# A change to a kernel

A Trainium2 kernel in Tile for eight cores. Each change is traced through the code before it is run; then its result is given, and at the end why.

## The inputs

From the reference program:

~~~python
kernel_name = 'mk_prb_d1_jaxref_r8_a6505d'
~~~

The reference program's inputs, by name, type and shape, before any split over the cores:

~~~text
L0_attn_x: bfloat16 [2, 2048, 128]
L0_attn_Wq: bfloat16 [128, 128]
L0_attn_Wk: bfloat16 [128, 128]
L0_attn_Wv: bfloat16 [128, 128]
L0_attn_Wo: bfloat16 [128, 128]
L0_attn_Wf: bfloat16 [16, 128]
L0_attn_delta: bfloat16 [16]
L0_attn_norm_weight: bfloat16 [128]
L0_ffn_Wr: bfloat16 [8, 128]
L0_ffn_W1: bfloat16 [8, 512, 128]
L0_ffn_W2: bfloat16 [8, 128, 512]
L0_ffn_W3: bfloat16 [8, 512, 128]
~~~

## The kernel

This version passes the check below.

~~~python
import numpy as np
import ml_dtypes
from concourse import mybir, bass
AF = mybir.ActivationFunctionType
ALU = mybir.AluOpType
AX = mybir.AxisListType
F32, BF, F16 = mybir.dt.float32, mybir.dt.bfloat16, mybir.dt.float16
ACT = mybir.EngineType.Activation
ALLC = [list(range(8))]
def input_shard_spec():
    e8 = ("core_a", "core_b", "hbm")
    return {
        "L0_attn_x": ("core_a", ("core_b", "hbm"), None),
        "L0_ffn_W1": (e8, None, None),
        "L0_ffn_W2": (e8, None, None),
        "L0_ffn_W3": (e8, None, None),
    }
def _tables():
    p = np.arange(128)
    c = np.arange(128)
    i = np.arange(32)
    same = (p[:, None] // 32) == (c[None] // 32)
    b = {}
    b["SU"] = same & (p[:, None] > c[None])
    b["TRI"] = same & (p[:, None] <= c[None])
    b["triS"] = (p[:, None] < c[None])
    b["BD"] = (p[:, None] // 8 == c[None] // 8)
    b["BM"] = ((p % 32 // 8)[:, None] == (i // 8)[None])
    b["NEG"] = np.where(i[None] < (p % 32)[:, None], -30000.0, 0.0)
    b["code"] = np.tile(8.0 - np.arange(1, 8), 4)[None].repeat(128, 0)
    b["M16"] = np.repeat((p % 32)[:, None] <= i[None], 16, axis=1)
    off, o, tabs = {}, 0, []
    for t in (b,):
        o = 0
        for k, v in t.items():
            off[k] = (len(tabs), o, o + v.shape[1])
            o += v.shape[1]
        tabs.append(np.concatenate([np.asarray(v, np.float32) for v in t.values()], 1).astype(ml_dtypes.bfloat16))
    g = np.zeros((8, 128, 8), np.float32)
    for r in range(8):
        for q in range(8):
            g[r, :, q] = float(q // 4 == r // 4 and q < r)
    return tabs, off, g
class _Sched:
    LAT = {"PE": 240, "DVE": 140, "ACT": 160, "POOL": 140, "SP": 100, "DMA": 0}
    def __init__(self, banks):
        self.ops, self.wr, self.banks = [], {}, banks
    def op(self, eng, fn, r=(), w=(), ps=(), t0=0, lat=None, pri=0, after=()):
        eng = eng if isinstance(eng, dict) else dict([eng])
        i = len(self.ops)
        deps = set(after)
        for k in r:
            deps |= set(self.wr[k])
        for k in w:
            self.wr.setdefault(k, []).append(i)
        self.ops.append(dict(i=i, eng=eng, fn=fn, deps=deps, ps=tuple(ps), t0=t0, lat=lat, pri=pri))
        return i
    def run(self):
        ops = self.ops
        succ = [[] for _ in ops]
        for o in ops:
            for d in o["deps"]:
                succ[d].append(o["i"])
        rank = [0] * len(ops)
        for o in reversed(ops):
            d = min(o["eng"].values())
            rank[o["i"]] = o["pri"] + d + max([rank[k] + 100 for k in succ[o["i"]]], default=0)
        users = {}
        for o in ops:
            for p in o["ps"]:
                users.setdefault(p, set()).add(o["i"])
        free = {}
        bank = [0.0] * self.banks
        held = {}
        start, end, eng_of = {}, {}, {}
        left = {o["i"]: len(o["deps"]) for o in ops}
        todo = {o["i"] for o in ops if not o["deps"]}
        order = []
        while todo:
            best = None
            for i in todo:
                o = ops[i]
                need = [p for p in o["ps"] if p not in held]
                avail = sorted(bank)
                if len(need) > len(avail):
                    continue
                tb = avail[len(need) - 1] if need else 0
                for e, d in o["eng"].items():
                    t = max(free.get(e, 0), o["t0"], tb)
                    for k in o["deps"]:
                        l = ops[k]["lat"]
                        if l is None:
                            l = self.LAT[eng_of[k]]
                        if e == "PE" and eng_of[k] == "PE":
                            l = 0
                        t = max(t, end[k] + l)
                    key = (t, -rank[i], t + d, i)
                    if best is None or key < best[0]:
                        best = (key, i, e, t, d, need)
            assert best is not None, "no bank"
            _, i, e, t, d, need = best
            todo.discard(i)
            o = ops[i]
            start[i], end[i], eng_of[i] = t, t + d, e
            free[e] = t + d
            for p in need:
                bank.sort()
                bank.pop(0)
                held[p] = True
            for p in o["ps"]:
                users[p].discard(i)
                held[p] = max(held[p] if held[p] is not True else 0, t + d + 100)
                if not users[p]:
                    bank.append(held[p])
            order.append((t, i))
            for k in succ[i]:
                left[k] -= 1
                if not left[k]:
                    todo.add(k)
        assert len(order) == len(ops)
        for _, i in sorted(order):
            ops[i]["fn"](eng_of[i])
        return max(end.values()), start, end, eng_of
def kernel(tc, ins, outs):
    nc = tc.nc
    out = outs[0]
    x = ins["L0_attn_x"]
    tabs, off, gt = _tables()
    tbd = nc.inline_tensor(tabs[0], name="ctab_b")
    gtd = nc.inline_tensor(gt, name="ctab_g")
    def act_set(k):
        return nc.scalar.add_instruction(mybir.InstLoadActFuncSet(
            name=nc.get_next_instruction_name(), act_func_set_id=k, engine=ACT, ins=[], outs=[]))
    with (
        tc.sbuf_pool(name="wrk", bufs=1) as wp,
        tc.psum_pool(name="mm", bufs=8) as pm,
        tc.manual_schedule(),
    ):
        sc_ = _Sched(8)
        op = sc_.op
        ENG = {"DVE": nc.vector, "ACT": nc.scalar, "POOL": nc.gpsimd, "PE": nc.tensor, "SP": nc.sync}
        pst = {}
        def ps(name, shape=(128, 512), dt=F32):
            if name not in pst:
                pst[name] = pm.tile(list(shape), dt, name="mmt", tag="mm")
            return pst[name]
        def sb(name, shape, dt=BF):
            return wp.tile(list(shape), dt, name=name)
        def V(n, k=1.0):
            return ("DVE", 62 + n * 1.042 * k)
        def cp(e, o, i):
            (nc.scalar.copy if e == "ACT" else ENG[e].tensor_copy)(o, i)
        def evac(n):
            return {"ACT": 52 + n * 0.833, "DVE": 65 + n * 1.042}
        def mmc(n, cnt=1):
            return ("PE", cnt * max(n / 2.2 + 3, 27))
        xm = sb("xm", [128, 4, 128])
        w1n, w3n = sb("w1n", [128, 4, 128]), sb("w3n", [128, 4, 128])
        w2n = sb("w2n", [128, 512])
        wa = sb("wa", [128, 4, 128])
        wr, wf = sb("wr", [8, 128]), sb("wf", [16, 128])
        ctb = sb("ctb", [128, tabs[0].shape[1]])
        drow, nw = sb("drow", [1, 16]), sb("nw", [128, 1])
        gate = sb("gate", [128, 8], F32)
        def load(name, dst, src, t):
            op(("SP", 20), lambda e: nc.sync.dma_start(out=dst, in_=src), w=[name], t0=0, lat=t, pri=10 ** 6)
        load("xm", xm[:], x[0].rearrange("(p c) d -> p c d", c=4), 2650)
        load("w1n", w1n[:], ins["L0_ffn_W1"][0].rearrange("(p f) d -> p f d", f=4), 3000)
        load("w3n", w3n[:], ins["L0_ffn_W3"][0].rearrange("(p f) d -> p f d", f=4), 3400)
        load("w2n", w2n[:], ins["L0_ffn_W2"][0], 3750)
        load("wa2", wa[:, 2], ins["L0_attn_Wv"][:, :], 4000)
        load("wa1", wa[:, 1], ins["L0_attn_Wk"][:, :], 4350)
        load("ctb", ctb[:], tbd[:, :], 5300)
        load("wa0", wa[:, 0], ins["L0_attn_Wq"][:, :], 5500)
        load("wa3", wa[:, 3], ins["L0_attn_Wo"][:, :], 5900)
        def ldgate(e):
            pid = nc.sync.partition_id()
            nc.sync.dma_start(out=gate[:], in_=gtd[bass.ds(pid, 1)].rearrange("o p r -> (o p) r"))
        op(("SP", 20), ldgate, w=["gate"], lat=6500, pri=10 ** 6)
        def C(k):
            t, a, b = off[k]
            return ctb[:, a:b]
        op(("ACT", 1283), lambda e: act_set(6), w=["set6"], pri=10 ** 6)
        ident = sb("ident", [128, 128])
        ones = sb("ones", [128, 128])
        zrow = sb("zrow", [128, 512])
        op(("DVE", 150), lambda e: nc.vector.memset(ones[:], 1.0), w=["ones"], pri=10 ** 6)
        op(("DVE", 200), lambda e: nc.vector.memset(zrow[:], 0.0), w=["zrow"], pri=10 ** 6)
        op(("POOL", 250), lambda e: nc.gpsimd.affine_select(ident[:], ones[:], pattern=[[1, 128]], base=0, channel_multiplier=-1, compare_op=ALU.is_equal, fill=0.0), r=["ones"], w=["ident"], pri=10 ** 6)
        for n, d, s_ in (("wr", wr[:], ins["L0_ffn_Wr"][:, :]), ("wf", wf[:], ins["L0_attn_Wf"][:, :]),
                         ("drow", drow[:], ins["L0_attn_delta"][:].rearrange("(o h) -> o h", o=1)),
                         ("nw", nw[:], ins["L0_attn_norm_weight"][:].rearrange("(p o) -> p o", o=1))):
            op(("POOL", 500), lambda e, d=d, s_=s_: nc.gpsimd.dma_start(out=d, in_=s_), w=[n], lat=1700, pri=10 ** 5)
        def ms(name, t, v, d, eng="DVE", pri=5000):
            op((eng, d), lambda e: ENG[e].memset(t, v), w=[name], pri=pri)
        ohp = sb("ohp", [128, 49])
        ms("ohp0", ohp[:], 0.0, 60)
        ab = sb("ab", [128, 32, 16], F32)
        ms("ab0", ab[:, :, 0:1], 0.0, 45)
        z16 = sb("z16", [128, 16], F32)
        ms("z16", z16[:], 0.0, 30)
        apb = sb("apb", [128, 16])
        ms("apb0", apb[:, 0:1], 1.0, 20)
        ab8 = sb("ab8", [128, 32, 8], F32)
        ms("ab80", ab8[:, :, 0:1], 0.0, 45)
        vs = sb("vs", [128, 4, 4, 128])
        ms("vs0", vs[:], 0.0, 600)
        vb = sb("vb", [128, 16, 4, 4, 8])
        ms("vb0", vb[:], 0.0, 600)
        wkx = sb("wkx", [128, 4, 4, 4, 8])
        ms("wkx0", wkx[:], 0.0, 200)
        Wb = sb("Wb", [128, 128, 16])
        ms("Wb0", Wb[:], 0.0, 1735, "POOL", 0)
        iot = sb("iot", [128, 896], F16)
        op(("POOL", 820), lambda e: nc.gpsimd.iota(iot[:], pattern=[[1, 896]], base=0, channel_multiplier=0, allow_small_or_imprecise_dtypes=True), w=["iot"])
        negp = sb("negp", [128, 1], F16)
        op(("POOL", 100), lambda e: nc.gpsimd.iota(negp[:], pattern=[[0, 1]], base=0, channel_multiplier=-1, allow_small_or_imprecise_dtypes=True), w=["negp"])
        id16 = sb("id16", [128, 128], F16)
        op(("POOL", 230), lambda e: nc.gpsimd.tensor_copy(id16[:], ident[:]), r=["ident"], w=["id16"])
        for k in range(5):
            op(("PE", 430), lambda e, k=k: nc.tensor.matmul(ps("warm")[:], lhsT=zrow[:, 0:128], rhs=zrow[:], start=True, stop=True), r=["zrow"], w=[f"warm{k}"], ps=["warm"], pri=10 ** 6 - k)
        xT = sb("xT", [128, 4, 128])
        op(("PE", 430), lambda e: [nc.tensor.transpose(ps("xT", (128, 4, 128), BF)[:, c], xm[:, c], ident[:]) for c in range(4)], r=["xm", "ident"], w=["xTp"], ps=["xT"])
        op(evac(512), lambda e: cp(e, xT[:], ps("xT")[:]), r=["xTp"], w=["xT"], ps=["xT"])
        st6 = sb("st6", [128, 4, 6], F32)
        mv = sb("mv", [128, 4, 2], F32)
        for c in range(4):
            op(("DVE", 202), lambda e, c=c: nc.vector.bn_stats(st6[:, c], xm[:, c]), r=["xm"], w=[f"st{c}"])
        for c in range(4):
            op(("DVE", 75), lambda e, c=c: nc.vector.bn_aggr(mv[:, c], st6[:, c]), r=[f"st{c}"], w=["mv"])
        rstd = sb("rstd", [128, 4], F32)
        rs1 = sb("rs1", [128, 4], F32)
        rs2 = sb("rs2", [128, 4], F32)
        op(("DVE", 70), lambda e: nc.vector.tensor_scalar(rs1[:], mv[:, :, 1], 1e-5, None, op0=ALU.add), r=["mv"], w=["rs1"])
        op(("ACT", 97), lambda e: nc.scalar.activation(rs2[:], rs1[:], AF.Ln), r=["rs1", "set6"], w=["rs2"])
        op(("ACT", 97), lambda e: nc.scalar.activation(rstd[:], rs2[:], AF.Exp, scale=-0.5), r=["rs2"], w=["rstd"])
        wm1, wm2 = sb("wm1", [8, 1], F32), sb("wm2", [8, 1], F32)
        wrc, whi, wlo = sb("wrc", [8, 128], F32), sb("whi", [8, 128]), sb("wlo", [8, 128])
        op(V(128), lambda e: nc.vector.tensor_reduce(wm1[:], wr[:], axis=AX.X, op=ALU.add), r=["wr"], w=["wm1"])
        op(V(1), lambda e: nc.vector.tensor_scalar(wm2[:], wm1[:], 1.0 / 128.0, None, op0=ALU.mult), r=["wm1"], w=["wm2"])
        op(V(128), lambda e: nc.vector.tensor_scalar(wrc[:], wr[:], wm2[:], None, op0=ALU.subtract), r=["wm2"], w=["wrc"])
        op(V(64), lambda e: nc.vector.tensor_copy(whi[:], wrc[:]), r=["wrc"], w=["whi"])
        op(V(128), lambda e: nc.vector.tensor_tensor(wlo[:], wrc[:], whi[:], op=ALU.subtract), r=["wrc", "whi"], w=["wlo"])
        wsT = sb("wsT", [128, 32])
        wfT = wsT[:, 0:16]
        def t_ws(e):
            t = ps("ws", (128, 32), BF)
            nc.tensor.transpose(t[:, 0:16], wf[:], ident[0:16, 0:16])
            nc.tensor.transpose(t[:, 16:24], whi[:], ident[0:8, 0:8])
            nc.tensor.transpose(t[:, 24:32], wlo[:], ident[0:8, 0:8])
        op(("PE", 200), t_ws, r=["wf", "whi", "wlo", "ident"], w=["wsp"], ps=["ws"])
        op(evac(32), lambda e: cp(e, wsT[:], ps("ws")[:]), r=["wsp"], w=["wsT"], ps=["ws"])
        wown = sb("wown", [128, 4, 384])
        wall = sb("wall", [128, 4, 8, 384])
        def t_w(f):
            def go(e):
                t = ps(f"tw{f}", (128, 3, 128), BF)
                nc.tensor.transpose(t[:, 0], w1n[:, f], ident[:])
                nc.tensor.transpose(t[:, 1], w3n[:, f], ident[:])
                nc.tensor.transpose(t[:, 2], w2n[:].rearrange("d (p f) -> d f p", f=4)[:, f], ident[:])
            return go
        for f in range(4):
            op(("PE", 320), t_w(f), r=["w1n", "w3n", "w2n", "ident"], w=[f"tw{f}"], ps=[f"tw{f}"], pri=8000 if f == 0 else 0)
            op({"ACT": 371, "DVE": 330}, lambda e, f=f: cp(e, wown[:, f].rearrange("p (k c) -> p k c", k=3), ps(f"tw{f}")[:]), r=[f"tw{f}"], w=[f"wown{f}"], ps=[f"tw{f}"], pri=8000 if f == 0 else 0)
        colw = tc.collective(replica_groups=ALLC, shared_outs=[wall[:]], sems=4)
        st = {}
        def bcw(f):
            def go(e):
                if f == 0:
                    st["cw"] = colw.__enter__()
                cc = st["cw"]
                inc = cc.remote_dma_broadcast_einops(wall[:, f], wown[:, f], remote_sem=cc.sems[f], repeat="R p c -> S p R c")
                cc.wait_inc(cc.sems[f], inc, acquire=[wall[:, f]])
                if f == 3:
                    colw.__exit__(None, None, None)
            return go
        for f in range(4):
            op(("POOL", 80), bcw(f), r=[f"wown{f}"] + ([f"bc{f-1}"] if f else []), w=[f"bc{f}"], lat=0, pri=10 ** 5 - f)
            op(("DMA", 2250), lambda e: None, r=[f"bc{f}"], w=[f"wall{f}"], lat=1300 if f == 0 else 500, t0=0)
        xn = sb("xn", [128, 4, 128])
        xnT = sb("xnT", [128, 512])
        for c in range(4):
            op(V(128, 1.2), lambda e, c=c: nc.vector.tensor_scalar(xn[:, c], xm[:, c], mv[:, c, 0:1], rstd[:, c:c + 1], op0=ALU.subtract, op1=ALU.mult), r=["mv", "rstd", "xm"], w=[f"xn{c}"])
            op(("PE", 107), lambda e, c=c: nc.tensor.transpose(ps(f"xnT{c//2}", (128, 2, 128), BF)[:, c % 2], xn[:, c], ident[:]), r=[f"xn{c}"], w=[f"xnTp{c//2}"], ps=[f"xnT{c//2}"])
        for k in range(2):
            op(evac(256), lambda e, k=k: cp(e, xnT[:].rearrange("d (p c) -> d c p", c=4)[:, 2 * k:2 * k + 2], ps(f"xnT{k}")[:]), r=[f"xnTp{k}"], w=["xnT"], ps=[f"xnT{k}"])
        xns = ["xn0", "xn1", "xn2", "xn3"]
        waT = sb("waT", [128, 3, 128])
        nwf = sb("nwf", [128, 1], F32)
        woT = sb("woT", [128, 128])
        wvf = sb("wvf", [128, 4, 36])
        for k in range(4):
            op(("PE", 107), lambda e, k=k: nc.tensor.transpose(ps(f"wa{k}", (128, 128), BF)[:], wa[:, k], ident[:]), r=[f"wa{k}", "ident"], w=[f"waTp{k}"], ps=[f"wa{k}"])
        op(evac(128), lambda e: cp(e, wvf[:, :, 0:32].rearrange("d h (r v) -> d h r v", r=4), ps("wa2")[:].rearrange("d (r h v) -> d h r v", r=4, h=4)), r=["waTp2"], w=["wvf"], ps=["wa2"])
        op(evac(16), lambda e: cp(e, wvf[:, :, 32:36], wfT.rearrange("d (r h) -> d h r", r=4)), r=["wsT"], w=["wvf"])
        for k in (1, 2, 0):
            op(evac(128), lambda e, k=k: cp(e, waT[:, k], ps(f"wa{k}")[:]), r=[f"waTp{k}"], w=[f"waT{k}"], ps=[f"wa{k}"])
        op(V(1), lambda e: nc.vector.tensor_copy(nwf[:], nw[:]), r=["nw"], w=["nwf"])
        op(V(128), lambda e: nc.vector.tensor_scalar(woT[:], ps("wa3")[:], nwf[:], None, op0=ALU.mult), r=["waTp3", "nwf"], w=["woT"], ps=["wa3"])
        for h in range(4):
            op(("POOL", 150), lambda e, h=h: nc.gpsimd.tensor_copy(wkx[:, h, :, h], waT[:, 1].rearrange("d (r h v) -> d h r v", r=4, h=4)[:, h]), r=["waT1", "wkx0"], w=["wkx"])
        dl = sb("dl", [128, 20], F32)
        def t_dl(e):
            t = ps("dl", (128, 20))
            nc.tensor.matmul(t[:, 0:16], lhsT=ones[0:1, :], rhs=drow[:], start=True, stop=True, skip_group_check=True)
            for h in range(4):
                nc.tensor.matmul(t[32 * h:32 * h + 32, 16:20], lhsT=ones[0:1, 0:32], rhs=drow[:].rearrange("o (r h) -> o h r", h=4)[:, h],
                                 start=True, stop=True, skip_group_check=True)
        op(("PE", 300), t_dl, r=["ones", "drow"], w=["dlp"], ps=["dl"])
        op(V(20), lambda e: nc.vector.tensor_copy(dl[:], ps("dl")[:]), r=["dlp"], w=["dl"], ps=["dl"])
        op(("PE", 120), lambda e: [nc.tensor.matmul(ps("zn", (128, 4, 16))[:, c], lhsT=xnT[:, 128 * c:128 * c + 128], rhs=wfT, start=True, stop=True) for c in range(4)],
           r=["xnT", "wsT"], w=["znp"], ps=["zn"])
        for k in range(2):
            op(("PE", 32 * 30 + 100), lambda e, k=k: [nc.tensor.matmul(ps(f"vz{k}", (128, 8, 36))[32 * h:32 * h + 32, s], lhsT=xnT[:, 256 * k + 32 * s:256 * k + 32 * s + 32], rhs=wvf[:, h], start=True, stop=True, skip_group_check=True)
                                                for s in range(8) for h in range(4)], r=["xnT", "wvf"], w=[f"vzp{k}"], ps=[f"vz{k}"])
        z = sb("z", [128, 128], F32)
        op(V(64), lambda e: nc.vector.tensor_tensor(z[:, 64:128].rearrange("p (c h) -> p c h", c=4), ps("zn")[:], dl[:, 0:16].unsqueeze(1).to_broadcast([128, 4, 16]), op=ALU.add), r=["znp", "dl"], w=["z"], ps=["zn"])
        for k in range(2):
            op(V(32), lambda e, k=k: nc.vector.tensor_tensor(z[:, 32 * k:32 * k + 32].rearrange("p (s r) -> p s r", r=4), ps(f"vz{k}")[:, :, 32:36], dl[:, 16:20].unsqueeze(1).to_broadcast([128, 8, 4]), op=ALU.add), r=[f"vzp{k}", "dl"], w=["z"], ps=[f"vz{k}"])
        la, lb, lc = sb("la", [128, 128], F32), sb("lb", [128, 128], F32), sb("lc", [128, 128], F32)
        op(("ACT", 200), lambda e: nc.scalar.activation(la[:], z[:], AF.Abs), r=["z"], w=["la"])
        op(("ACT", 200), lambda e: nc.scalar.activation(lb[:], la[:], AF.Exp, scale=-1.0), r=["la"], w=["lb"])
        op(("ACT", 200), lambda e: nc.scalar.activation(lc[:], lb[:], AF.Ln, bias=1.0), r=["lb"], w=["lc"])
        lf = sb("lf", [128, 128])
        op(V(128), lambda e: nc.vector.scalar_tensor_tensor(lf[:], z[:], 0.0, lc[:], op0=ALU.min, op1=ALU.subtract), r=["lc", "z"], w=["lf"])
        vc = sb("vc", [128, 16, 4, 8])
        for k in range(2):
            op(evac(256), lambda e, k=k: cp(e, vc[:, 8 * k:8 * k + 8], ps(f"vz{k}")[:, :, 0:32].rearrange("p s (r v) -> p s r v", r=4)), r=[f"vzp{k}"], w=["vc"], ps=[f"vz{k}"])
        for h in range(4):
            op(("POOL", 550), lambda e, h=h: nc.gpsimd.tensor_copy(vb[32 * h:32 * h + 32, :, :, h], vc[32 * h:32 * h + 32]), r=["vc", "vb0"], w=["vb"])
        lf8 = sb("lf8", [128, 4, 128])
        op(("POOL", 550), lambda e: nc.gpsimd.tensor_copy(lf8[:].rearrange("p c (h d) -> p (c h) d", d=8), lf[:, 64:128].unsqueeze(2).to_broadcast([128, 64, 8])), r=["lf"], w=["lf8"])
        op(mmc(64), lambda e: nc.tensor.matmul(ps("ex", (128, 64))[:], lhsT=C("SU"), rhs=lf[:, 64:128], start=True, stop=True), r=["lf", "ctb"], w=["exp"], ps=["ex"])
        ex = sb("ex", [128, 64])
        op(("ACT", 105), lambda e: nc.scalar.activation(ex[:], ps("ex")[:], AF.Exp), r=["exp"], w=["ex"], ps=["ex"])
        LF = sb("LF", [128, 32, 64])
        op(("DVE", 1135), lambda e: nc.vector.tensor_tensor(
            LF[:].rearrange("p i (a b) -> p i a b", a=4),
            lf[:, 0:64].rearrange("p (a b) -> p a b", a=4).unsqueeze(1).to_broadcast([128, 32, 4, 16]),
            C("M16").rearrange("p (i b) -> p i b", i=32).unsqueeze(2).to_broadcast([128, 32, 4, 16]), op=ALU.mult), r=["lf", "ctb"], w=["LF"])
        LFv = LF[:].rearrange("p i (s r) -> p r s i", r=4)
        eL = sb("eL", [128, 512])
        a16 = sb("a16", [128, 16], F32)
        op(mmc(128, 4), lambda e: [nc.tensor.matmul(ps("eL")[:, 128 * c:128 * c + 128], lhsT=lf8[:, c], rhs=C("TRI"), start=True, stop=True) for c in range(4)], r=["lf8", "ctb"], w=["eLp"], ps=["eL"])
        op(("ACT", 65), lambda e: nc.scalar.activation(a16[:], ps("eL")[:].rearrange("p (s i) -> p s i", i=32)[:, :, 31], AF.Exp), r=["eLp"], w=["a16"], ps=["eL"])
        op(("ACT", 478), lambda e: nc.scalar.activation(eL[:], ps("eL")[:], AF.Exp), r=["eLp"], w=["eL"], ps=["eL"])
        op(("POOL", 523), lambda e: nc.gpsimd.tensor_copy(ab[:, :, 1:16], a16[:, 1:16].unsqueeze(1).to_broadcast([128, 32, 15])), r=["a16", "ab0"], w=["ab"])
        E = [sb(f"E{r}", [128, 512]) for r in range(4)]
        def mmE(r):
            def go(e):
                t = ps(f"E{r}", (128, 16, 32))
                nc.tensor.matmul(t[:], lhsT=ident[:], rhs=C("NEG").unsqueeze(1).to_broadcast([128, 16, 32]), start=True, stop=False)
                nc.tensor.matmul(t[:], lhsT=C("SU"), rhs=LFv[:, r], start=False, stop=True)
            return go
        for r in range(4):
            op(mmc(512, 2), mmE(r), r=["LF", "ctb", "ident"], w=[f"Ep{r}"], ps=[f"E{r}"])
            op(("ACT", 478), lambda e, r=r: nc.scalar.activation(E[r][:], ps(f"E{r}")[:].rearrange("p s i -> p (s i)"), AF.Exp), r=[f"Ep{r}"], w=[f"E{r}"], ps=[f"E{r}"])
        op(("ACT", 1283), lambda e: act_set(18), r=["E0", "E1", "E2", "E3", "eL", "a16", "ex", "rstd", "lc"], w=["set18"], lat=0)
        op(mmc(128, 4), lambda e: [nc.tensor.matmul(ps("kp", (128, 4, 128))[:, c], lhsT=xnT[:, 128 * c:128 * c + 128], rhs=waT[:, 1], start=True, stop=True) for c in range(4)], r=["xnT", "waT1"], w=["kp"], ps=["kp"])
        kn, kd, vn = sb("kn", [128, 4, 128]), sb("kd", [128, 4, 128]), sb("vn", [128, 4, 128])
        op(("ACT", 478), lambda e: nc.scalar.activation(kn[:], ps("kp")[:], AF.Silu), r=["kp", "set18"], w=["kn"], ps=["kp"])
        op(("DVE", 602), lambda e: nc.vector.tensor_tensor(kd[:].rearrange("p c (h d) -> p (c h) d", d=8), kn[:].rearrange("p c (h d) -> p (c h) d", d=8),
                                                           ex[:].unsqueeze(2).to_broadcast([128, 64, 8]), op=ALU.mult), r=["kn", "ex"], w=["kd"])
        op(mmc(128, 4), lambda e: [nc.tensor.matmul(ps("vp", (128, 4, 128))[:, c], lhsT=xnT[:, 128 * c:128 * c + 128], rhs=waT[:, 2], start=True, stop=True) for c in range(4)], r=["xnT", "waT2"], w=["vp"], ps=["vp"])
        op(evac(512), lambda e: cp(e, vn[:], ps("vp")[:]), r=["vp"], w=["vn"], ps=["vp"])
        for u in range(4):
            op(("POOL", 550) if u >= 2 else ("DVE", 202), lambda e, u=u: ENG[e].tensor_copy(vs[32 * u:32 * u + 32, u], vn[32 * u:32 * u + 32]), r=["vn", "vs0"], w=["vs"])
        qT = sb("qT", [128, 512])
        op(mmc(512), lambda e: nc.tensor.matmul(ps("qp")[:], lhsT=waT[:, 0], rhs=xnT[:], start=True, stop=True), r=["xnT", "waT0"], w=["qp"], ps=["qp"])
        op(("ACT", 478), lambda e: nc.scalar.activation(qT[:], ps("qp")[:], AF.Silu), r=["qp", "set18"], w=["qT"], ps=["qp"])
        kx = sb("kx", [128, 16, 4, 32])
        for h in range(4):
            op(mmc(512), lambda e, h=h: nc.tensor.matmul(ps(f"kx{h}")[:], lhsT=wkx[:, h].rearrange("d r h v -> d (r h v)"), rhs=xnT[:], start=True, stop=True), r=["wkx", "xnT", "Ep3"], w=[f"kxp{h}"], ps=[f"kx{h}"])
            op(("ACT", 478), lambda e, h=h: nc.scalar.activation(kx[:, :, h], ps(f"kx{h}")[:].rearrange("p (s i) -> p s i", i=32), AF.Silu), r=[f"kxp{h}", "set18"], w=["kx"], ps=[f"kx{h}"])
        op(mmc(128, 16), lambda e: [nc.tensor.matmul(ps("U", (128, 32, 16))[32 * r:32 * r + 32, :, 4 * c:4 * c + 4].rearrange("p v s -> p s v"),
                                                     lhsT=kd[:, c, 32 * r:32 * r + 32], rhs=vs[:, :, c, 32 * r:32 * r + 32],
                                                     start=True, stop=True, skip_group_check=True) for c in range(4) for r in range(4)], r=["kd", "vs"], w=["Up"], ps=["U"])
        Um = sb("Um", [128, 32, 16], F32)
        op(V(512), lambda e: nc.vector.tensor_tensor(Um[:], ps("U")[:], C("BM").unsqueeze(2).to_broadcast([128, 32, 16]), op=ALU.mult), r=["Up", "ctb"], w=["Um"], ps=["U"])
        S = sb("S", [128, 32, 16])
        op(("DVE", 1116), lambda e: nc.vector.tensor_tensor_scan(S[:].rearrange("p v s -> p (v s)"), ab[:].rearrange("p v s -> p (v s)"), Um[:].rearrange("p v s -> p (v s)"), 0.0, op0=ALU.mult, op1=ALU.add), r=["Um", "ab"], w=["S"])
        ap16 = sb("ap16", [128, 16], F32)
        op(V(32), lambda e: nc.vector.tensor_tensor_scan(ap16[:], a16[:], z16[:], 1.0, op0=ALU.mult, op1=ALU.add), r=["a16", "z16"], w=["ap16"])
        snd = sb("snd", [128, 33], F32)
        op(V(1), lambda e: nc.vector.tensor_copy(snd[:, 32:33], ap16[:, 15:16]), r=["ap16"], w=["snd"])
        op(V(32), lambda e: nc.vector.tensor_copy(snd[:, 0:32], S[:, :, 15]), r=["S"], w=["snd"])
        sts = sb("sts", [128, 8, 33], F32)
        def bcs(e):
            with tc.collective(replica_groups=ALLC, shared_outs=[sts[:]], sems=1) as cc:
                inc = cc.remote_dma_broadcast_einops(sts[:], snd[:], remote_sem=cc.sems[0], repeat="R p c -> S p R c")
                cc.wait_inc(cc.sems[0], inc, acquire=[sts[:]])
        op(("POOL", 80), bcs, r=["snd", "bc3"], w=["bcs"], lat=2500, pri=10 ** 5)
        for r in range(4):
            op(("POOL", 550), lambda e, r=r: nc.gpsimd.tensor_copy(Wb[32 * r:32 * r + 32, 32 * r:32 * r + 32], S[32 * r:32 * r + 32]), r=["S", "Wb0"], w=["Wb"])
        qt = sb("qt", [128, 16, 32])
        op(V(512, 0.5), lambda e: nc.vector.tensor_tensor(qt[:].rearrange("p s i -> p (s i)"), qT[:], eL[:], op=ALU.mult), r=["qT", "eL"], w=["qt"])
        op(V(16), lambda e: nc.vector.tensor_copy(apb[:, 1:16], ap16[:, 0:15]), r=["ap16", "apb0"], w=["apb"])
        qc = sb("qc", [128, 16, 32])
        op(("POOL", 1000), lambda e: nc.gpsimd.tensor_tensor(qc[:], qt[:], apb[:].unsqueeze(2).to_broadcast([128, 16, 32]), op=ALU.mult), r=["qt", "apb"], w=["qc"])
        def mmlg(e):
            t = ps("lg", (128, 4, 8))
            for c in range(4):
                nc.tensor.matmul(t[:, c], lhsT=xT[:, c], rhs=wsT[:, 16:24], start=True, stop=False)
                nc.tensor.matmul(t[:, c], lhsT=xT[:, c], rhs=wsT[:, 24:32], start=False, stop=True)
        op(mmc(8, 8), mmlg, r=["xT", "wsT"], w=["lgp"], ps=["lg"])
        lg, lm = sb("lg", [128, 4, 8], F32), sb("lm", [128, 4], F32)
        oh0, oh1 = sb("oh0", [128, 4, 7], F32), sb("oh1", [128, 4, 7], F32)
        em = sb("em", [128, 4], F32)
        oh = ohp[:, 21:49].rearrange("p (c e) -> p c e", c=4)
        code = C("code").rearrange("p (c e) -> p c e", c=4)
        def b7(t):
            return t[:].unsqueeze(2).to_broadcast([128, 4, 7])
        op(V(32), lambda e: nc.vector.tensor_tensor(lg[:], ps("lg")[:], rstd[:].unsqueeze(2).to_broadcast([128, 4, 8]), op=ALU.mult), r=["lgp", "rstd"], w=["lg"], ps=["lg"])
        op(V(28), lambda e: nc.vector.tensor_reduce(lm[:], lg[:, :, 1:8], axis=AX.X, op=ALU.max), r=["lg"], w=["lm"])
        op(V(28), lambda e: nc.vector.tensor_tensor(oh0[:], lg[:, :, 1:8], b7(lm), op=ALU.is_equal), r=["lm", "lg"], w=["oh0"])
        op(V(28), lambda e: nc.vector.tensor_tensor(oh1[:], oh0[:], code, op=ALU.mult), r=["oh0", "ctb"], w=["oh1"])
        op(V(28), lambda e: nc.vector.tensor_reduce(em[:], oh1[:], axis=AX.X, op=ALU.max), r=["oh1"], w=["em"])
        op(V(28), lambda e: nc.vector.tensor_tensor(oh, code, b7(em), op=ALU.is_equal), r=["em", "ohp0"], w=["oh"])
        def mmrk(e):
            t = ps("rk", (128, 28))
            nc.tensor.matmul(t[:], lhsT=C("triS"), rhs=ohp[:, 21:49], start=True, stop=False)
            for k in range(1, 4):
                nc.tensor.matmul(t[:], lhsT=ones[:], rhs=ohp[:, 21 - 7 * k:49 - 7 * k], start=False, stop=(k == 3))
        op(mmc(28, 4), mmrk, r=["oh", "ohp0", "ones", "ctb"], w=["rkp"], ps=["rk"])
        rk28, rk = sb("rk28", [128, 4, 7], F32), sb("rk", [128, 4], F32)
        s1, s2, bad, slot = (sb(n, [128, 4], F32) for n in ("s1", "s2", "bad", "slot"))
        slh = sb("slh", [128, 4], F16)
        op(V(28), lambda e: nc.vector.tensor_tensor(rk28[:], ps("rk")[:].rearrange("p (c e) -> p c e", c=4), oh, op=ALU.mult), r=["rkp", "oh"], w=["rk28"], ps=["rk"])
        op(V(28), lambda e: nc.vector.tensor_reduce(rk[:], rk28[:], axis=AX.X, op=ALU.add), r=["rk28"], w=["rk"])
        op(V(4), lambda e: nc.vector.tensor_scalar(s1[:], em[:], -128.0, 896.0, op0=ALU.mult, op1=ALU.add), r=["em"], w=["s1"])
        op(V(4), lambda e: nc.vector.tensor_scalar(bad[:], rk[:], 127.5, 4096.0, op0=ALU.is_gt, op1=ALU.mult), r=["rk"], w=["bad"])
        op(V(4), lambda e: nc.vector.tensor_tensor(s2[:], s1[:], rk[:], op=ALU.add), r=["rk", "s1"], w=["s2"])
        op(V(4), lambda e: nc.vector.tensor_tensor(slot[:], s2[:], bad[:], op=ALU.add), r=["s2", "bad"], w=["slot"])
        op(V(4), lambda e: nc.vector.tensor_tensor(slh[:], s2[:], bad[:], op=ALU.add), r=["s2", "bad"], w=["slh"])
        gd, gth, g0, gr = (sb(n, [128, 4], F32) for n in ("gd", "gth", "g0", "gr"))
        op(V(4), lambda e: nc.vector.tensor_tensor(gd[:], lg[:, :, 0], lm[:], op=ALU.subtract), r=["lg", "lm"], w=["gd"])
        op(("ACT", 97), lambda e: nc.scalar.activation(gth[:], gd[:], AF.Tanh, scale=0.5), r=["gd", "set18"], w=["gth"])
        op(V(4), lambda e: nc.vector.tensor_scalar(gr[:], gth[:], -0.5, 0.5, op0=ALU.mult, op1=ALU.add), r=["gth"], w=["gr"])
        op(V(4), lambda e: nc.vector.tensor_scalar(g0[:], gth[:], 0.5, 0.5, op0=ALU.mult, op1=ALU.add), r=["gth"], w=["g0"])
        G = sb("G", [128, 4, 896])
        xg = sb("xg", [128, 896])
        for c in range(4):
            op(("DVE", 363), lambda e, c=c: nc.vector.tensor_scalar(G[:, c], iot[:], slot[:, c:c + 1], None, op0=ALU.is_equal), r=["slot", "iot"], w=[f"G{c}"])
            for k in range(2):
                op(mmc(448), lambda e, c=c, k=k: nc.tensor.matmul(ps(f"xg{k}", (128, 448))[:], lhsT=xn[:, c], rhs=G[:, c, 448 * k:448 * k + 448], start=(c == 0), stop=(c == 3)),
                   r=[f"xn{c}", f"G{c}"] + ([f"xgp{k}"] if c else []), w=[f"xgp{k}"], ps=[f"xg{k}"])
        for k in range(2):
            op(evac(448), lambda e, k=k: cp(e, xg[:, 448 * k:448 * k + 448], ps(f"xg{k}")[:]), r=[f"xgp{k}"], w=["xg"], ps=[f"xg{k}"])
        def mmsr(e):
            t = ps("sr")
            nc.tensor.matmul(t[:], lhsT=id16[:], rhs=negp[:].to_broadcast([128, 512]), start=True, stop=False, skip_group_check=True)
            for c in range(4):
                nc.tensor.matmul(t[:, 128 * c:128 * c + 128], lhsT=slh[:, c:c + 1].to_broadcast([128, 128]), rhs=id16[:], start=False, stop=True, skip_group_check=True)
        op(mmc(512, 2), mmsr, r=["slh", "id16", "negp"], w=["srp"], ps=["sr"])
        srow = sb("srow", [128, 512], F16)
        op(evac(512), lambda e: cp(e, srow[:], ps("sr")[:]), r=["srp"], w=["srow"], ps=["sr"])
        GT = sb("GT", [128, 7, 512])
        for e_ in range(7):
            op(("DVE", 202), lambda e, k=e_: nc.vector.tensor_scalar(GT[:, k], srow[:], 128.0 * k, None, op0=ALU.is_equal), r=["srow"], w=[f"GT{e_ // 4}"])
        def w1(f, e):
            return wall[:, f, e, 0:128]
        def w3(f, e):
            return wall[:, f, e, 128:256]
        def w2(f, e):
            return wall[:, f, e, 256:384]
        sls = []
        ES = ((0,), (1, 2, 3, 4), (5, 6, 7))
        def ffn(f, g):
            es = ES[g]
            n = 512 if g == 0 else 128 * len(es)
            nm = f"{f}_{g}"
            s_, h_ = sb("sl" + nm, [128, n]), sb("hh" + nm, [128, n])
            xin = ["xnT"] if g == 0 else ["xg"]
            def up(which, wfn):
                def go(e):
                    t = ps(which + nm, (128, n))
                    if g == 0:
                        nc.tensor.matmul(t[:], lhsT=wfn(f, 0), rhs=xnT[:], start=True, stop=True)
                    else:
                        for j, ex_ in enumerate(es):
                            nc.tensor.matmul(t[:, 128 * j:128 * j + 128], lhsT=wfn(f, ex_), rhs=xg[:, 128 * ex_ - 128:128 * ex_], start=True, stop=True, skip_group_check=True)
                return go
            d = mmc(512) if g == 0 else mmc(128, len(es))
            op(d, up("a", w1), r=xin + [f"wall{f}", "Ep3"], w=["a" + nm], ps=["a" + nm, "b" + nm])
            op(d, up("b", w3), r=xin + [f"wall{f}", "a" + nm], w=["b" + nm], ps=["b" + nm])
            op(("ACT", 52 + 0.833 * n), lambda e: nc.scalar.activation(s_[:], ps("a" + nm)[:], AF.Silu), r=["a" + nm, "set18"], w=["sl" + nm], ps=["a" + nm])
            op(V(n), lambda e: nc.vector.tensor_tensor(h_[:], ps("b" + nm)[:], s_[:], op=ALU.mult), r=["b" + nm, "sl" + nm], w=["hh" + nm], ps=["b" + nm])
            sls.append("sl" + nm)
            def down(e):
                y = ps(f"y{g}", (128, 4, 128))
                for j in range(n // 128):
                    l = h_[:].rearrange("p (q c) -> p c q", c=4)[:, j] if g == 0 else h_[:, 128 * j:128 * j + 128]
                    nc.tensor.matmul(y[:, j], lhsT=l, rhs=w2(f, es[0] if g == 0 else es[j]), start=(f == 0 and j == 0), stop=(f == 3), skip_group_check=True)
            op(mmc(128, n // 128), down, r=["hh" + nm] + ([f"y{g}_{f-1}"] if f else []), w=[f"y{g}_{f}"], ps=[f"y{g}"])
        for f in range(4):
            for g in range(3):
                ffn(f, g)
        Pm = [sb(f"P{r}", [128, 512]) for r in range(4)]
        for r in range(4):
            op(("PE", 16 * 30 + 100), lambda e, r=r: [nc.tensor.matmul(ps(f"A{r}")[:, 32 * s:32 * s + 32], lhsT=kx[32 * r:32 * r + 32, s].rearrange("p h i -> p (h i)"), rhs=qT[32 * r:32 * r + 32, 32 * s:32 * s + 32],
                                                            start=True, stop=True, skip_group_check=True) for s in range(16)], r=["kx", "qT"], w=[f"A{r}"], ps=[f"A{r}"])
            op(V(512), lambda e, r=r: nc.vector.tensor_tensor(Pm[r][:], ps(f"A{r}")[:], E[r][:], op=ALU.mult), r=[f"A{r}", f"E{r}"], w=[f"P{r}"], ps=[f"A{r}"])
        def oT():
            return ps("oT")
        op(mmc(512), lambda e: nc.tensor.matmul(oT()[:], lhsT=zrow[0:1, 0:128], rhs=zrow[0:1, :], start=True, stop=False, skip_group_check=True), r=["zrow", "P0"], w=["oTz"], ps=["oT"])
        for r in range(4):
            op(("PE", 16 * 30 + 100), lambda e, r=r: [nc.tensor.matmul(oT()[32 * r:32 * r + 32, 32 * s:32 * s + 32], lhsT=vb[:, s, r].rearrange("p h d -> p (h d)"), rhs=Pm[r][:, 32 * s:32 * s + 32],
                                                            start=False, stop=False, skip_group_check=True) for s in range(16)], r=[f"P{r}", "vb", "oTz"], w=["oTa"], ps=["oT"])
        op(("PE", 15 * 30 + 100), lambda e: [nc.tensor.matmul(oT()[:, 32 * s:32 * s + 32], lhsT=Wb[:, :, s - 1], rhs=qt[:, s], start=False, stop=False, skip_group_check=True) for s in range(1, 16)],
           r=["Wb", "qt", "oTz"], w=["oTa"], ps=["oT"])
        gm = sb("gm", [128, 8], F32)
        sg, sc = sb("sg", [128, 32, 8], F32), sb("sc", [128, 32, 8], F32)
        Sd = sb("Sd", [128, 128])
        op(V(8), lambda e: nc.vector.scalar_tensor_tensor(gm[:], sts[:, :, 32], -1.0, gate[:], op0=ALU.add, op1=ALU.mult), r=["bcs", "gate"], w=["gm"])
        op(("DVE", 185), lambda e: nc.vector.tensor_scalar(ab8[:, :, 1:8], gm[:, 1:8].unsqueeze(1).to_broadcast([128, 32, 7]), 1.0, None, op0=ALU.add), r=["gm", "ab80"], w=["ab8"])
        op(("DVE", 335), lambda e: nc.vector.tensor_tensor(sg[:], sts[:, :, 0:32].rearrange("p r v -> p v r"), gate[:].unsqueeze(1).to_broadcast([128, 32, 8]), op=ALU.mult), r=["bcs", "gate"], w=["sg"])
        op(("DVE", 582), lambda e: nc.vector.tensor_tensor_scan(sc[:].rearrange("p v r -> p (v r)"), ab8[:].rearrange("p v r -> p (v r)"), sg[:].rearrange("p v r -> p (v r)"), 0.0, op0=ALU.mult, op1=ALU.add), r=["ab8", "sg"], w=["sc"])
        op(("DVE", 202), lambda e: nc.vector.tensor_tensor(Sd[:].rearrange("p (r v) -> p r v", r=4), sc[:, :, 7].unsqueeze(1).to_broadcast([128, 4, 32]),
                                                           C("BD").rearrange("p (r v) -> p r v", r=4), op=ALU.mult), r=["sc", "ctb"], w=["Sd"])
        op(mmc(512), lambda e: nc.tensor.matmul(oT()[:], lhsT=Sd[:], rhs=qc[:].rearrange("p s i -> p (s i)"), start=False, stop=True, skip_group_check=True), r=["Sd", "qc", "oTa", "oTz"], w=["oT"], ps=["oT"])
        ob, o2 = sb("ob", [128, 512]), sb("o2", [128, 512])
        op(evac(512), lambda e: cp(e, ob[:], oT()[:]), r=["oT"], w=["ob"], ps=["oT"])
        op(("ACT", 478), lambda e: nc.scalar.activation(o2[:], oT()[:], AF.Square), r=["oT"], w=["o2"], ps=["oT"])
        op(mmc(4, 4), lambda e: [nc.tensor.matmul(ps("ssq", (128, 4))[:, c:c + 1], lhsT=o2[:].rearrange("p (q c) -> p c q", c=4)[:, c], rhs=ones[:, 0:1], start=True, stop=True, skip_group_check=True) for c in range(4)],
           r=["o2", "ones"], w=["ssq"], ps=["ssq"])
        r1, r2, rr = (sb(n, [128, 4], F32) for n in ("r1", "r2", "rr"))
        op(V(4), lambda e: nc.vector.tensor_scalar(r1[:], ps("ssq")[:], 1.0 / 128.0, 1e-6, op0=ALU.mult, op1=ALU.add), r=["ssq"], w=["r1"], ps=["ssq"])
        op(mmc(128, 4), lambda e: [nc.tensor.matmul(ps("at", (128, 4, 128))[:, c], lhsT=ob[:].rearrange("p (q c) -> p c q", c=4)[:, c], rhs=woT[:], start=True, stop=True, skip_group_check=True) for c in range(4)],
           r=["ob", "woT"], w=["at"], ps=["at"])
        op(("ACT", 1283), lambda e: act_set(6), r=sls + ["kx", "kn", "qT", "gth"], w=["set6b"], lat=0)
        op(("ACT", 97), lambda e: nc.scalar.activation(r2[:], r1[:], AF.Ln), r=["r1", "set6b"], w=["r2"])
        op(("ACT", 97), lambda e: nc.scalar.activation(rr[:], r2[:], AF.Exp, scale=-0.5), r=["r2"], w=["rr"])
        a0, a1 = sb("a0", [128, 4, 128], F32), sb("a1", [128, 4, 128], F32)
        res = sb("res", [128, 512])
        ys = sb("ys", [128, 7, 128])
        op(evac(512), lambda e: cp(e, ys[:, 0:4], ps("y1")[:]), r=["y1_3"], w=["ys0"], ps=["y1"])
        op(evac(384), lambda e: cp(e, ys[:, 4:7], ps("y2")[:, 0:3]), r=["y2_3"], w=["ys1"], ps=["y2"])
        for k, es in enumerate(((0, 1, 2, 3), (4, 5, 6))):
            op(mmc(128, 4 * len(es)), lambda e, es=es: [nc.tensor.matmul(ps("yc", (128, 4, 128))[:, c], lhsT=GT[:, ee, 128 * c:128 * c + 128], rhs=ys[:, ee], start=(ee == 0 and c == 0), stop=(ee == 6), skip_group_check=True)
                                             for ee in es for c in range(4)], r=[f"GT{k}", f"ys{k}"] + (["yc0"] if k else []), w=[f"yc{k}"], ps=["yc"])
        for c in range(4):
            op(("DVE", 263), lambda e, c=c: nc.vector.scalar_tensor_tensor(a0[:, c], ps("y0")[:, c], g0[:, c:c + 1], xm[:, c], op0=ALU.mult, op1=ALU.add), r=["y0_3", "g0"], w=[f"a0{c}"], ps=["y0"])
            op(("DVE", 263), lambda e, c=c: nc.vector.scalar_tensor_tensor(a1[:, c], ps("at")[:, c], rr[:, c:c + 1], a0[:, c], op0=ALU.mult, op1=ALU.add), r=["at", "rr", f"a0{c}"], w=[f"a1{c}"], ps=["at"])
            op(("DVE", 263), lambda e, c=c: nc.vector.scalar_tensor_tensor(res[:, 128 * c:128 * c + 128], ps("yc")[:, c], gr[:, c:c + 1], a1[:, c], op0=ALU.mult, op1=ALU.add), r=["yc0", "yc1", "gr", f"a1{c}"], w=["res"], ps=["yc"])
        every = sb("every", [128, 8, 512])
        def bco(e):
            with tc.collective(replica_groups=ALLC, shared_outs=[every[:]], sems=1) as cc:
                inc = cc.remote_dma_broadcast_einops(every[:], res[:], remote_sem=cc.sems[0], repeat="R p c -> S p R c")
                cc.wait_inc(cc.sems[0], inc, acquire=[every[:]])
        op(("POOL", 80), bco, r=["res", "bcs"], w=["every"], lat=4000)
        ov = out[:, :, :].rearrange("b (q p c) d -> p (b q) (c d)", q=4, c=4)
        op(("SP", 50), lambda e: nc.sync.dma_start(out=ov[:, 0:4], in_=every[:, 0:4]), r=["every"])
        op(("SP", 50), lambda e: nc.sync.dma_start(out=ov[:, 4:8], in_=every[:, 4:8]), r=["every"])
        span = sc_.run()
~~~

## The check

Each version is built for the chip and then run in the instruction-level simulator with its race detector on. The run must end, and the outputs must be finite and agree with the reference within bounds. A version can fail by a data race, a semaphore race, a deadlock, NaN or inf, wrong values, a read of memory that it has not written, or a refusal by the build. The simulator fills memory that was never written with NaN and refuses most reads of bytes that still belong to an earlier tile. Tile gives a tile its slot at its first write; tiles of one tag take their slots in the order in which the code first writes them, while other ready work may be reordered; a deadlock over slots is found when the kernel is built.

## Change 1, to the kernel above

~~~diff
--- before.py
+++ after.py
@@ -1,11 +1,13 @@
 import numpy as np
 import ml_dtypes
 from concourse import mybir, bass
+from concourse.replica_groups import get_cc_xor_peer_info
 AF = mybir.ActivationFunctionType
 ALU = mybir.AluOpType
 AX = mybir.AxisListType
 F32, BF, F16 = mybir.dt.float32, mybir.dt.bfloat16, mybir.dt.float16
 ACT = mybir.EngineType.Activation
+POOL = mybir.EngineType.Pool
 ALLC = [list(range(8))]
 def input_shard_spec():
     e8 = ("core_a", "core_b", "hbm")
@@ -162,8 +164,10 @@
         ctb = sb("ctb", [128, tabs[0].shape[1]])
         drow, nw = sb("drow", [1, 16]), sb("nw", [128, 1])
         gate = sb("gate", [128, 8], F32)
+        nload = []
         def load(name, dst, src, t):
-            op(("SP", 20), lambda e: nc.sync.dma_start(out=dst, in_=src), w=[name], t0=0, lat=t, pri=10 ** 6)
+            nload.append(name)
+            op(("SP", 20), lambda e: nc.sync.dma_start(out=dst, in_=src), w=[name], t0=0, lat=t, pri=10 ** 8 - 10 ** 6 * len(nload))
         load("xm", xm[:], x[0].rearrange("(p c) d -> p c d", c=4), 2650)
         load("w1n", w1n[:], ins["L0_ffn_W1"][0].rearrange("(p f) d -> p f d", f=4), 3000)
         load("w3n", w3n[:], ins["L0_ffn_W3"][0].rearrange("(p f) d -> p f d", f=4), 3400)
@@ -543,12 +547,22 @@
             op(("DVE", 263), lambda e, c=c: nc.vector.scalar_tensor_tensor(a1[:, c], ps("at")[:, c], rr[:, c:c + 1], a0[:, c], op0=ALU.mult, op1=ALU.add), r=["at", "rr", f"a0{c}"], w=[f"a1{c}"], ps=["at"])
             op(("DVE", 263), lambda e, c=c: nc.vector.scalar_tensor_tensor(res[:, 128 * c:128 * c + 128], ps("yc")[:, c], gr[:, c:c + 1], a1[:, c], op0=ALU.mult, op1=ALU.add), r=["yc0", "yc1", "gr", f"a1{c}"], w=["res"], ps=["yc"])
         every = sb("every", [128, 8, 512])
-        def bco(e):
+        ms("every0", every[:, 1:8], 0.0, 3200, "POOL", 0)
+        def gather(e):
             with tc.collective(replica_groups=ALLC, shared_outs=[every[:]], sems=1) as cc:
-                inc = cc.remote_dma_broadcast_einops(every[:], res[:], remote_sem=cc.sems[0], repeat="R p c -> S p R c")
-                cc.wait_inc(cc.sems[0], inc, acquire=[every[:]])
-        op(("POOL", 80), bco, r=["res", "bcs"], w=["every"], lat=4000)
+                for arm in tc.SwitchCoreId([POOL]):
+                    rank = arm.logical % 8
+                    if rank:
+                        peer = get_cc_xor_peer_info(arm.logical, rank, node_id_4=arm.node_id_4)
+                        cc.remote_dma(every[:, rank], res[:], remote_sem=cc.sems[0], pid=peer.peer_pid,
+                                      routing_id=peer.peer_routing_id, dma_engine_mask=peer.peer_dma_mask)
+                    else:
+                        cc.wait_entry_barrier(synchronizes=[every[:]])
+                        inc = sum(bin(get_cc_xor_peer_info(arm.logical + r, r, node_id_4=arm.node_id_4).peer_dma_mask).count("1") for r in range(1, 8))
+                        cc.wait_inc(cc.sems[0], inc, acquire=[every[:]])
+        op(("POOL", 80), gather, r=["res", "bcs", "every0"], w=["every"], lat=4000)
         ov = out[:, :, :].rearrange("b (q p c) d -> p (b q) (c d)", q=4, c=4)
-        op(("SP", 50), lambda e: nc.sync.dma_start(out=ov[:, 0:4], in_=every[:, 0:4]), r=["every"])
+        op(("SP", 50), lambda e: nc.sync.dma_start(out=ov[:, 0:1], in_=res[:].unsqueeze(1)), r=["res"])
+        op(("SP", 50), lambda e: nc.sync.dma_start(out=ov[:, 1:4], in_=every[:, 1:4]), r=["every"])
         op(("SP", 50), lambda e: nc.sync.dma_start(out=ov[:, 4:8], in_=every[:, 4:8]), r=["every"])
         span = sc_.run()
~~~

### Trace

1. The hunks, in order.
- Imports: `get_cc_xor_peer_info` is brought in, and `POOL = mybir.EngineType.Pool` is defined.
- `load`: a list `nload` is added, and `pri` changes from `10 ** 6` to `10 ** 8 - 10 ** 6 * len(nload)`. This touches the issue order of nine SP loads.
- Tail, preparation: `ms("every0", every[:, 1:8], 0.0, 3200, "POOL", 0)` is new. It touches slots 1 to 7 of `every` [128, 8, 512] bf16.
- Tail, exchange: the broadcast `bco` becomes `gather`, in which ranks 1 to 7 send `res` into `every[:, rank]` of a peer and rank 0 waits on `cc.sems[0]`.
- Tail, output: `ov[:, 0:1]` now comes from `res`, `ov[:, 1:4]` and `ov[:, 4:8]` from `every`.

2. Load priorities. The first load, `xm`, gets 99,000,000, the second 98,000,000, and the ninth, `wa3`, 91,000,000. In `run`, `rank` adds `pri` to the longest successor path. The loads have no predecessors, so the large number does not spread to another operation. The key is `(t, -rank[i], ...)`, so the nine loads leave SP in written order, followed by `ldgate` at 10**6. Each load writes its own tile or its own slice of `wa`, and the readers' `r` lists are unchanged. The lambda closes over `dst` and `src`, which are parameters of each `load` call, so each keeps its own pair. This is an ordering change only.

3. Can the altered model order break the PSUM slots? Operations still come out sorted by `(t, i)`. A new tile name takes a bank only where `need` fits in `bank`, with t no earlier than that bank's free time, which is the last user's end plus 100. At most eight names are held at any modelled time, against `bufs=8`. The new memset and gather carry no `ps`. No wait cycle over slots follows.

4. Space. `every` was already [128, 8, 512] bf16, 8,192 bytes per partition. The diff adds no tile, so there is no growth.

5. The new memset. On GpSimd it writes SBUF, 7 x 512 = 3,584 bf16 elements per partition, which is legal; no PSUM operand is involved. Apart from `gather`, its Pool neighbours, among them the memset of `Wb`, the `tensor_copy` operations and the two earlier collectives, do not touch `every`. It can start while Pool is idle, since its rank is low. The key `every0` is in the `r` list of `gather`, so the modelled order puts it earlier, and Tile sees the access to `every` in any case.

6. Could a peer's data land in rank 0's `every` and then be overwritten by rank 0's zeros? That needs a sender to start before rank 0's memset has finished. Pool program order alone would not be enough: the Trainium skill's GPSIMD page says the eight Q7 cores are not held together by consecutive Pool instructions. The line that addresses this is `shared_outs=[every[:]]`, on which the collective is opened. It names the whole buffer, hence the memset's bytes. The sending arm has no printed barrier call, and neither did the old broadcast, which also wrote remote buffers. Whether `remote_dma` itself waits for entry is inside the collective and is not printed. The explicit `cc.wait_entry_barrier` call in the only arm that sends nothing is consistent with sends doing it themselves, but the printed lines do not prove it.

7. Destinations by hand. `rank = arm.logical % 8`, and the peer is logical xor rank.
- Rank 1: 1 xor 1 = 0, writes `every[:, 1]`.
- Rank 4: 4 xor 4 = 0, writes `every[:, 4]`.
- Rank 7: 7 xor 7 = 0, writes `every[:, 7]`.

The seven slots are disjoint, [128, 512] each, the same shape and dtype as `res[:]`. A group starting at a multiple of 8 gives its own base core as the peer. No two sends overlap, and none touches slot 0.

8. Semaphore count. The receiver sums, for r = 1 to 7, the set bits in `get_cc_xor_peer_info(arm.logical + r, r, ...)`'s `peer_dma_mask`. With `arm.logical` at the base, that call has the same logical core and xor distance as the sender's own call. Each term is therefore the popcount of the mask which that sender passes as `dma_engine_mask`. The Trainium skill's DMA page says each participating engine posts a strongly ordered +1 after its data, and that only the full count means landed. With one increment per masked engine, the sum is reached only when all seven sends are complete. All seven share one semaphore, but the wait is for the grand total, so an early completion of one cannot stand in for another. Is `node_id_4` possibly different between sender and receiver? Both take it from the arm, and all eight cores are in one group. The exact increment per engine of `remote_dma` is not printed.

9. Ranks 1 to 7 have no wait on `cc.sems[0]`. Does anything increment it there? All sends go to rank 0, so their copies of that semaphore stay at zero, and no wait is left hanging.

10. Output reads on rank 0. `ov[:, 0:1]` is [128, 1, 512] and `res[:].unsqueeze(1)` is [128, 1, 512], with `r=["res"]`. Slot 0 of `every` is never written now. The read slices are `1:4` and `4:8`, so slot 0 is never read. Slots 1 to 7 are read after `acquire=[every[:]]`. The three stores cover ov slots 0, 1 to 3 and 4 to 7: complete and disjoint.

11. Waits removed with the broadcast. The old `wait_inc` ran on every core. Now ranks 1 to 7 read `every` for output after only their own memset, which is the only writer of those bytes there. `res` is read by the send and by the store, and is never rewritten. The dropped key `bcs` is in the new `r` list again, so collectives keep their order on all cores.

12. Output on ranks 1 to 7. Rank 3, for instance, stores its own `res` at ov slot 0 and zeros at slots 1 to 7. That is finite, but it is not the full result. If each core's copy were compared, this would be wrong values. If the result is taken from rank 0, the full tensor is there in the right order. The printed code holds only `input_shard_spec` and nothing that says which core's `out` counts. The memset keeps the other cores' stores finite, which suits a design in which only rank 0 delivers. This stays the largest open point, with no line to close it.

13. Weighing. No printed line gives a certain race, hang, unwritten read or illegal operand. Slot arithmetic, semaphore total and coverage of `out` are consistent on rank 0. The riskiest new access is the remote write into rank 0's `every` against its memset, which `shared_outs=[every[:]]` addresses if sends await entry. The main alternative is wrong values through the incomplete `out` of cores 1 to 7, followed by a race if sends skip the entry barrier. The forecast is that the version passes.

Verdict before the run: it passes the check (chance of passing: 68 in 100).

### Result

The version passed the check.

## Why change 1 passed

A near version read memory that it had not written, or went out of bounds:

~~~text
concourse.bass_interp.WorkerFailure: Worker process crashed during simulation: 2 (exit code 1), 4 (exit code 1), 5 (exit code 1), 6 (exit code 1), 7 (exit code 1)
Worker 2 raised RuntimeError: Attempt to read data for sbuf tensor every_237 (id: 141) accessed memory that's uninitialized
(The other workers' errors are in this exception's `raised`, and on stderr.)
~~~

From that version to this one:

~~~diff
--- before.py
+++ after.py
@@ -548,4 +548,5 @@
             op(("DVE", 263), lambda e, c=c: nc.vector.scalar_tensor_tensor(res[:, 128 * c:128 * c + 128], ps("yc")[:, c], gr[:, c:c + 1], a1[:, c], op0=ALU.mult, op1=ALU.add), r=["yc0", "yc1", "gr", f"a1{c}"], w=["res"], ps=["yc"])
         every = sb("every", [128, 8, 512])
+        ms("every0", every[:, 1:8], 0.0, 3200, "POOL", 0)
         def gather(e):
             with tc.collective(replica_groups=ALLC, shared_outs=[every[:]], sems=1) as cc:
@@ -560,5 +561,5 @@
                         inc = sum(bin(get_cc_xor_peer_info(arm.logical + r, r, node_id_4=arm.node_id_4).peer_dma_mask).count("1") for r in range(1, 8))
                         cc.wait_inc(cc.sems[0], inc, acquire=[every[:]])
-        op(("POOL", 80), gather, r=["res", "bcs"], w=["every"], lat=4000)
+        op(("POOL", 80), gather, r=["res", "bcs", "every0"], w=["every"], lat=4000)
         ov = out[:, :, :].rearrange("b (q p c) d -> p (b q) (c d)", q=4, c=4)
         op(("SP", 50), lambda e: nc.sync.dma_start(out=ov[:, 0:1], in_=res[:].unsqueeze(1)), r=["res"])
~~~

The easiest place to break is the output on cores 1 to 7. Each of their arms only sends: `cc.remote_dma(every[:, rank], res[:], ...)` targets the `every` of a peer, which is the group's first core. Nothing arrives in their own copy. Yet the stores after the switch run on every core and read `every[:, 1:4]` and `every[:, 4:8]`.

The added `ms("every0", every[:, 1:8], 0.0, 3200, "POOL", 0)` writes exactly those seven slots. Putting `"every0"` in the gather's `r` places the memset before it. Slot 0 is never written, but it is not read either, since `ov[:, 0:1]` comes from `res`.

The near version lacks just that memset and its key. Worker 2 reported a read of `every_237` as uninitialized, and workers 4 to 7 crashed too. The message names no reading instruction, but the only printed lines that read `every` are the two output stores. The deciding rule, that an output store's read of unwritten SBUF bytes stops the run, comes from the message and the check.

On the first core `acquire=[every[:]]` holds the later stores until the seven sends are counted. A wait supplies ordering, not bytes, so it could not have saved the other cores. Behaviour on a chip is not run.

The trace in hindsight. The forecast was right. Step 11 decided it by finding the memset to be "the only writer of those bytes there" on cores 1 to 7, with step 12 on the zeros. Step 13 called the remote write against the memset the riskiest new access.

Step 9 is false in "Ranks 1 to 7 have no wait on `cc.sems[0]`" and in "their copies of that semaphore stay at zero": arms announcing different totals are padded at the join up to the largest, and what depends on the buffer after the join waits for that count. Step 11 is false in "after only their own memset": those reads come after the join and also wait for the padded count. It is also loose in "The old `wait_inc` ran on every core": the call executes nothing and only declares a count, for which the later uses of `every` wait.

Steps 6 and 8 rested on unprinted lines, namely whether sends await entry and what `remote_dma` adds per engine. The pass settles both for the simulator. It also settles step 12's doubt: zeros in the outputs of cores 1 to 7 did not fail the check.

To carry over. When an all-to-all broadcast becomes a gather to one core while every core still executes the output stores, check who writes each slice that the non-receiving cores read, since a wait for a count writes nothing.
